# A change to a kernel

A Trainium2 kernel in raw Bass. Each change is traced through the code before it is run; then its result is given, and at the end why.

## The inputs

The reference program's inputs, by name, type and shape:

~~~text
x: float32 [8, 128, 512]
itok_B_9_3973: int32 [8]
condB_codebook: float32 [8]
L0_cond_conv_w: float32 [1, 1, 5]
L0_ffn_w_gate: float32 [1376, 512]
L0_ffn_w_up: float32 [1376, 512]
L0_ffn_w_down: float32 [512, 1376]
L1_cond_weight: float32 [512, 512]
L1_cond_scale_log: float32 [512, 4, 1]
L1_cond_lora_A: float32 [64, 512]
L1_cond_lora_B: float32 [512, 64]
L1_ffn_W_base: float32 [512, 512]
L1_ffn_b_base: float32 [512]
L1_ffn_lora_A: float32 [16, 8, 512]
L1_ffn_lora_B: float32 [16, 512, 8]
L1_ffn_router_W: float32 [16, 512]
L1_ffn_router_b: float32 [16]
L1_ffn_domain_prior: float32 [16]
L1_ffn_active: int32 [4]
~~~

## The kernel

This version passes the check below. Parts that the changes do not touch are left out, as marked.

~~~python
from contextlib import ExitStack
import concourse.bass as bass
from concourse import mybir
F32 = mybir.dt.float32
F32R = mybir.dt.float32r
BF16 = mybir.dt.bfloat16
I16 = mybir.dt.int16
I32 = mybir.dt.int32
ALU = mybir.AluOpType
ACT = mybir.ActivationFunctionType
AX = mybir.AxisListType
P = 128
NB, E, H = 8, 128, 512
F = 1376
KH = H // P
KF = -(-F // P)
FL = F - (KF - 1) * P
# ... lines 18 to 20 left out
NC = len(CHUNKS)
NCB = 8
NT = NCB - 1
# ... lines 24 to 27 left out
DELTA_FACTOR = LORA0_FACTOR / COPIES
NE, NACT, RK = 16, 4, 8
ZC = NACT * RK
ZL = ZC + NACT
# ... lines 32 to 38 stand in the diff
WARM_HEAD = 7
# ... lines 40 to 46 stand in the diff
SLOTS = 16
DOWN_PARTS = [(0, 3, P), (3, 3, P), (6, 2, P), (8, 2, P), (KF - 1, 1, FL)]
# ... lines 49 to 55 stand in the diff
        def sem(name):
            return ctx.enter_context(nc.semaphore(name))
        bank = [ctx.enter_context(nc.psum_tensor(f"bank{i}", [P, 512], F32)) for i in range(8)]
        bank_hT = [bank[0][:].bitcast(BF16), bank[1][:].bitcast(BF16)]
        bank_hTi = [bank[0][:].bitcast(I16), bank[1][:].bitcast(I16)]
        bank_down = bank[2]
        late = slice(HT_LATE * P, HT_LATE * P + H)
        bank_xT = [bank[6][:].bitcast(BF16)[:, 0:H]] + [bank_hT[1][:, late]] * (NB - 1)
        bank_xTi = [bank[6][:].bitcast(I16)[:, 0:H]] + [bank_hTi[1][:, late]] * (NB - 1)
        bank_x1T = bank[3]
        bank_zt = [bank[2], bank[1]]
        bank_zr = bank[3]
        bank_zs = [bank[3], bank[1]]
        bank_m = [bank[0], bank[1], bank[2], bank[3]]
        bank_ms = bank[3][:, SEL_END:SEL_END + KH * ZL]
        bank_delta = [bank[2], bank[3], bank[6], bank[7]]
        bank_cb = [bank[4], bank[5], bank[4], bank[5]]
# ... lines 73 to 79 stand in the diff
        bank_u = [bank[5], bank[7]]
        bank_y = [bank[i] for i in (4, 5, 6, 7, 2, 0, 4, 5, 6)]
        xs = sb("xs", [P, NB, H])
# ... lines 83 to 87 left out
        head_sb = sb("head_sb", [P, HEAD])
        lora_sb = head_sb[:, 0:2 * H].rearrange("p (i h) -> p i h", i=2)
        lora_a, lora_bt = lora_sb[:, 0, :], lora_sb[:, 1, :]
# ... lines 91 to 109 stand in the diff
        fold_tmp = sb("fold_tmp", [P, ZL])
        ones = sb("ones", [P, P])
        low_row = sb("low_row", [P, 1])
# ... lines 113 to 116 left out
        cbn = sb("cbn", [P, NCB])
        th = sb("th", [P, NT])
        step = sb("step", [P, NT])
        step_h = sb("step_h", [P, NT], F32R)
        step_l = sb("step_l", [P, NT])
        diag_h = sb("diag_h", [P, NB, P], F32R)
        diag_l = sb("diag_l", [P, NT, P], F32R)
# ... lines 124 to 126 left out
        cbh = sb("cbh", [P, NCB])
# ... lines 128 to 137 left out
        act_f = sb("act_f", [P, NACT])
        act_n = sb("act_n", [P, NACT])
        act8 = sb("act8", [P, NACT])
        sel_er = sb("sel_er", [P, 3 * ZC])
        sel_e = sb("sel_e", [NE, NACT])
        pr_bc = sb("pr_bc", [NE, 2, P])
        log_prior = sb("log_prior", [P, NACT])
        eps12 = sb("eps12", [P, 1])
        b_full = sb("b_full", [ZS, H])
        b_high = fr[0:ZS, 3, 3 * H:4 * H]
        b_stack = sb("b_stack", [ZS, H], F32R)
        len_f = sb("len_f", [P, NB])
        len_r = sb("len_r", [P, NB])
# ... lines 151 to 157 stand in the diff
        yrec = sb("yrec", [P, NB])
        ysilu = sb("ysilu", [P, NB])
        gate = sb("gate", [P, NB])
# ... lines 161 to 165 left out
        wsum = sb("wsum", [P, 3, len(DOWN_PARTS)])
# ... lines 167 to 194 left out
        m_s = sb("m_s", [P, KH, 2 * ZL], F32R)
        ms_h, ms_l = m_s[:, :, 0:ZL], m_s[:, :, ZL:2 * ZL]
        sel_f = sb("sel_f", [P, KH, ZL])
        zstack = wbt_flat[:, 0:NB * ZS].rearrange("p (b c) -> p b c", b=NB)
        zlt = raw[1][0:2 * ZL, 0:NB * P]
        zl = wbt_flat[:, NB * ZS:NB * (ZS + ZL)].rearrange("p (b c) -> p b c", b=NB)
        zz = wbt_flat[:, NB * (ZS + ZL):NB * (ZS + ZL + ZC)].rearrange("p (b c) -> p b c", b=NB)
        lg = sb("lg", [P, NB, NACT])
        lmax = sb("lmax", [P, NB])
        ex = sb("ex", [P, NB, NACT])
        esum = sb("esum", [P, NB])
# ... lines 206 to 212 stand in the diff
        ld_gate = [sem(f"ld_gate{k}") for k in range(KH)]
        ld_up = [sem(f"ld_up{k}") for k in range(KH)]
        ld_down = [sem(f"ld_down{i}") for i in range(len(DOWN_PARTS))]
        stored = sem("stored")
        iota_done = sem("iota_done")
        ident_done = sem("ident_done")
# ... lines 219 to 221 left out
        norm_done = sem("norm_done")
        inv_done = sem("inv_done")
# ... lines 224 to 230 stand in the diff
        sel_done = sem("sel_done")
        sel_ps = sem("sel_ps")
# ... lines 233 to 236 left out
        mask_done = sem("mask_done")
# ... lines 238 to 242 left out
        ymean_done = sem("ymean_done")
        conv_ps = sem("conv_ps")
        ycond_done = sem("ycond_done")
# ... lines 246 to 265 left out
        gate_ps = sem("gate_ps")
        gu_ps = sem("gu_ps")
        silu_done = sem("silu_done")
# ... lines 269 to 294 left out
        def _(sp):
# ... lines 296 to 299 left out
            def load_x(b):
                sp.dma_start(xs[:, b, :], x[b]).then_inc(ld_x[b], 16)
            def load_gate(k):
                sp.dma_start(raw_gate[:, k, :], gate_v[:, k, :]).then_inc(ld_gate[k], 16)
            def load_up(k):
                sp.dma_start(raw_up[:, k, :], up_v[:, k, :]).then_inc(ld_up[k], 16)
            def load_wbase(k):
                sp.dma_start(wbt[:, k, :], wbase_v[:, k, :]).then_inc(ld_wbase[k], 16)
            sp.dma_start(head_sb[:], head).then_inc(ld_head, 16)
            for k in range(KH):
                sp.dma_start(cond[:, k, :], cond_v[:, k, :]).then_inc(ld_cond[k], 16)
            sp.dma_start(rwp[:], router).then_inc(ld_router, 16)
            load_gate(0)
# ... lines 313 to 318 stand in the diff
            load_gate(3)
            load_up(0)
# ... lines 321 to 327 left out
            sp.dma_start(l1ab[:], lora1).then_inc(ld_exp, 16)
            sp.dma_start(b_full[3 * ZC:ZS, :], b_base).then_inc(ld_exp, 16)
            for b in range(5, NB):
                load_x(b)
            sp.wait_ge(cb_ps, KH)
            for i, (j0, n, rows) in enumerate(DOWN_PARTS):
                src = w_down_t[j0 * P:j0 * P + (n - 1) * P + rows, :].rearrange("(j p) h -> p j h", p=rows)
                sp.dma_start(raw_down[0:rows, j0:j0 + n, :], src).then_inc(ld_down[i], 16)
            for n, (b, h0, h1) in enumerate(RESULTS):
                sp.wait_ge(res_done, n + 1)
                sp.dma_start(out[b, :, h0:h1], xs[:, b, h0:h1]).then_inc(stored, 16)
# ... lines 339 to 345 stand in the diff
            pool.memset(ones[:], 1.0).then_inc(iota_done, 1)
            pool.wait_ge(iota_done, 3)
            pool.tensor_scalar(low_row[:], part[:], float(2 * ZC), None, ALU.is_ge).then_inc(rows_done, 1)
            pool.tensor_scalar(tmp_row[:], part[:], float(3 * ZC), None, ALU.is_equal).then_inc(rows_done, 1)
            pool.wait_ge(rows_done, 2)
            pool.tensor_tensor(low_row[:], low_row[:], tmp_row[:], ALU.subtract).then_inc(rows_done, 1)
# ... lines 352 to 371 stand in the diff
                pool.tensor_scalar(xq_i[:, b % 2, :], xs[:, b, :], gate[:, b:b + 1], qx[:, b:b + 1],
                                   ALU.mult, ALU.mult).then_inc(xq_pool_done, 1)
            def residual_scale(b):
                pool.wait_ge(hscale_done, b + 1)
                pool.tensor_scalar(s_d[:, b:b + 1], harow[:, b:b + 1], w127[:, 2:3], None, ALU.mult).then_inc(sd_done, 1)
# ... lines 377 to 384 left out
        def _(act):
            act.preload_act_table_set("natural_log_exp_and_others")
            act.wait_ge(ld_head, 16)
            act.activation(scl_inv[:], slog, ACT.Exp, scale=-1.0).then_inc(inv_done, 1)
            act.activation(scl[:], slog, ACT.Exp).then_inc(scl_done, 1)
            def scaled_weight(k):
                act.wait_ge(inv_done, 1)
                act.wait_ge(ld_cond[k], 16)
                for g in range(KH):
                    c = slice(g * GROUP, (g + 1) * GROUP)
                    ins = act.activation(cond[:, k, c], cond[:, k, c], ACT.Copy, scale=scl_inv[:, k, g:g + 1])
# ... lines 396 to 404 stand in the diff
                               scale=DELTA_FACTOR).then_inc(delta_done, 1)
            act.wait_ge(ident_done, 2)
# ... lines 407 to 422 left out
            for k in range(KH):
# ... lines 424 to 431 left out
                if k == 1:
                    delta_out(2)
                    act.wait_ge(eps_done, 3)
                    act.wait_ge(ld_router, 16)
# ... lines 436 to 440 left out
            def rounded_chunk(i, c):
# ... lines 442 to 447 left out
                act.activation(tern_i[:, n % 2, 0:KH * w].rearrange("p (k f) -> p k f", k=KH),
                               src[:, :, f0:f0 + w], ACT.Copy, scale=winv[:, i:i + 1]).then_inc(tern_int, 1)
            def x_evacuate(b):
# ... lines 451 to 453 left out
                act.activation(xq_t[:, b % 2, :, :], bank_xTi[b].rearrange("p (k e) -> p k e", k=KH),
                               ACT.Copy).then_inc(xt_done, 1)
            def conv_out(g):
                b0, b1 = GROUPS[g]
                act.wait_ge(conv_ps, g + 1)
                act.activation(ycond[:, b0:b1], bank_conv[g][:, 0:b1 - b0], ACT.Copy).then_inc(ycond_done, 1)
            def gate_silu(g):
                b0, b1 = GROUPS[g]
                act.wait_ge(ysafe_done, g + 1)
                act.activation(ysilu[:, b0:b1], ysafe[:, b0:b1], ACT.Silu).then_inc(ysilu_done, 1)
            def m_copy(k):
# ... lines 465 to 467 left out
                act.activation(m_full[:, k, :], bank_m[k][:], ACT.Copy).then_inc(mfull_done, 1)
            def m_high(k):
                act.wait_ge(mfull_done, k + 1)
                act.activation(m_h[:, k, :], m_full[:, k, :], ACT.Copy).then_inc(mh_done, 1)
# ... lines 472 to 483 left out
            def weight_sum_down(i):
                j0, n, rows = DOWN_PARTS[i]
                act.wait_ge(ld_down[i], 16)
                weight_sum(2, i, raw_down[0:rows, j0:j0 + n, :], rows)
            def rounded_down(i):
# ... lines 489 to 491 left out
                act.activation(tern_i[0:rows, i % 2, 0:n * H].rearrange("p (k f) -> p k f", k=n),
                               raw_down[0:rows, j0:j0 + n, :], ACT.Copy,
                               scale=winv[0:rows, 2:3]).then_inc(tern_int, 1)
            def silu_chunk(b, c):
# ... lines 496 to 500 left out
                act.activation(silu[:, n % 2, 0:w], bank_g[n % 2][:, 0:w], ACT.Silu,
                               scale=s_g[:, b:b + 1]).then_inc(silu_done, 1)
            def hidden_round(b):
# ... lines 504 to 506 left out
                act.activation(h_i[:, b % 2, :], hbuf[b % 2], ACT.Copy,
                               scale=hq[:, b:b + 1]).then_inc(hint_done, 1)
            def hidden_evacuate(b):
                for half, (j0, j1) in enumerate(((0, HT_EARLY), (HT_EARLY, KF - 1))):
# ... lines 511 to 516 left out
                    if half == 1:
                        act.activation(h_t[0:FL, b % 2, KF - 1, :], src[0:FL, (j1 - j0) * P:(j1 - j0 + 1) * P],
                                       ACT.Copy).then_inc(ht_done, 1)
                    act.activation(h_t[:, b % 2, j0:j1, :],
                                   src[:, 0:(j1 - j0) * P].rearrange("p (j e) -> p j e", e=P),
                                   ACT.Copy).then_inc(ht_done, 1)
            def x1_high(b):
                act.wait_ge(x1t_ps, b + 1)
                if b == 0:
                    act.wait_ge(tern_out, 2 * NC + len(DOWN_PARTS))
                act.activation(x1t_h[:, b, :, :], bank_x1T[:].rearrange("p (k e) -> p k e", k=KH),
                               ACT.Copy).then_inc(x1h_done, 1)
            for b in range(NB + 3):
                if b == 3:
                    gate_silu(2)
                if b < NB:
                    silu_chunk(b, 0)
                if b >= 4:
                    x1_high(b - 3)
# ... lines 536 to 547 stand in the diff
                    silu_chunk(b, 1)
                if b == 0:
# ... lines 550 to 556 stand in the diff
                                   ACT.Copy).then_inc(msh_done, 1)
                if 1 <= b <= NB:
# ... lines 559 to 561 left out
                if 1 <= b < NB - 1:
                    x_evacuate(b + 1)
                    if b + 1 in CONV_WITH_XT:
                        conv_out(CONV_WITH_XT[b + 1])
# ... lines 566 to 577 stand in the diff
                if b == 3:
                    x1_high(0)
# ... lines 580 to 584 left out
            for half in range(2):
                act.wait_ge(zlt_ps, half + 1)
                act.activation(zlt[:, 4 * half * P:4 * (half + 1) * P], bank_zt[half][0:2 * ZL, :],
                               ACT.Copy).then_inc(zlt_done, 1)
            act.wait_ge(lmax_done, 1)
            act.activation(ex[:], lg[:], ACT.Exp).then_inc(ex_done, 1)
            for i in range(2):
                act.wait_ge(zt_ps, i + 1)
                act.activation(zt[:, 4 * i:4 * i + 4, :], bank_zs[i][0:ZS, :].rearrange("p (b e) -> p b e", b=4),
                               ACT.Copy).then_inc(zt_done, 1)
        @block.tensor
        def _(pe):
# ... lines 597 to 604 left out
            pe.wait_ge(ld_head, 16)
            lora_delta(0)
            lora_delta(1)
            def weight_total(i, dst, parts):
                pe.wait_ge(wsum_done[i], parts)
                if i == 0:
                    pe.wait_ge(delta_done, KH)
                    pe.wait_ge(iota_done, 5)
                elif i == 1:
                    pe.wait_ge(wtot_read, 1)
                else:
                    pe.wait_ge(b_full_done, 1)
                pe.matmul(dst, ones[:], wsum[:, i, 0:parts], start=True, stop=True).then_inc(wtot_ps, 1)
            def selection(k):
                if k == 0:
                    pe.wait_ge(sel_done, 2)
                    pe.wait_ge(ld_exp, 32)
# ... lines 622 to 627 left out
                else:
                    for i in range(2):
                        mm = pe.matmul(bank_sel[:, KH * ZL + i * NACT:KH * ZL + (i + 1) * NACT], pr_bc[:, i, :],
                                       sel_e[:], start=True, stop=True)
                    mm.then_inc(sel_ps, 1)
            def codebook(k):
                if k >= 2:
                    pe.wait_ge(value_done, k - 1)
                for n, t in enumerate(T_ORDER):
                    if k == 0:
                        pe.wait_ge(diag_done, 2 * (n + 1))
                    i = NT * k + n
                    pe.wait_ge(mask_done, i + 1)
                    pe.matmul(bank_cb[k][:], diag_h[:, t, :], mask[i % SLOTS], start=(n == 0), stop=False)
                    mm = pe.matmul(bank_cb[k][:], diag_l[:, t, :], mask[i % SLOTS], start=False, stop=(n == NT - 1))
                    if n < NT - 1:
                        mm.then_inc(mask_used, 1)
                mm.then_inc(cb_ps, 1)
            def fold(o, k):
# ... lines 647 to 650 left out
                mm = pe.matmul(bank_m[k][:], cond[:, o, k * P:(k + 1) * P], wbt[:, o, :],
                               start=(o == 0), stop=(o == KH - 1))
                if o == KH - 1:
                    mm.then_inc(fold_ps, 1)
            def b_rows():
                pe.wait_ge(mfull_done, 3)
                pe.wait_ge(sel_done, 2)
                pe.wait_ge(ld_exp, 32)
# ... lines 659 to 666 stand in the diff
                          stop=True).then_inc(conv_ps, 1)
            def last_fold(k):
                if k == 0:
                    pe.wait_ge(sel_read, 2)
                for o in range(KH):
                    mm = pe.matmul(bank_ms[:, k * ZL:(k + 1) * ZL], cond[:, o, k * P:(k + 1) * P],
                                   sel_f[:, o, :], start=(o == 0), stop=(o == KH - 1))
                if k == KH - 1:
                    mm.then_inc(ms_ps, 1)
# ... lines 676 to 682 left out
            weight_total(0, bank_total[0], KH)
# ... lines 684 to 686 left out
            conv(0)
# ... lines 688 to 690 left out
            def x_transposes(b):
                pe.wait_ge(*((xq_done, b + 1) if b < 2 else (xq_pool_done, b - 1)))
                pe.wait_ge(ident_done, 2)
                if b == 0:
                    pe.wait_ge(ycond_done, 1)
# ... lines 696 to 699 left out
                if b in CONV_WITH_XT:
                    conv(CONV_WITH_XT[b])
                for k in range(KH):
                    mm = pe.transpose(bank_xT[b][:, k * P:(k + 1) * P], xq_bits[:, b % 2, k * P:(k + 1) * P],
                                      ident_b[:])
                mm.then_inc(xt_ps, 1)
            def last_columns(dst, high, low):
                for k in range(KH):
                    if k < KH - 1:
                        pe.matmul(dst[0:2 * ZL, :], m_s[:, k, :], high(k), start=(k == 0), stop=False)
                    pe.matmul(dst[0:ZL, :], m_s[:, k, 0:ZL], low(k), start=False, stop=False)
                return pe.matmul(dst[0:2 * ZL, :], m_s[:, KH - 1, :], high(KH - 1), start=False, stop=True)
            def gate_up(b, c):
# ... lines 713 to 717 left out
                    pe.wait_ge(tern_out, NC + c + 1)
                if n == 0:
# ... lines 720 to 725 stand in the diff
                mm.then_inc(gate_ps, 1)
                if n >= 2:
                    pe.wait_ge(hmul_done, n - 1)
                for k in range(KH):
                    mm = pe.matmul(bank_u[n % 2][:, 0:w], xq_t[:, b % 2, k, :], tern_u[:, k, f0:f0 + w],
                                   start=(k == 0), stop=(k == KH - 1))
                mm.then_inc(gu_ps, 1)
            def hidden_transposes(b):
                pe.wait_ge(hint_done, b + 1)
                for half, (j0, j1) in enumerate(((0, HT_EARLY), (HT_EARLY, KF))):
# ... lines 736 to 739 left out
                    for j in range(j0, j1):
                        rows = P if j < KF - 1 else FL
                        mm = pe.transpose(bank_hT[half][0:rows, (j - j0) * P:(j - j0 + 1) * P],
                                          h_bits[:, b % 2, j * P:j * P + rows], ident_b[:])
                    mm.then_inc(ht_ps, 1)
            def down(b):
# ... lines 746 to 750 left out
                firsts = [part[0] for part in DOWN_PARTS]
                for j in range(KF):
# ... lines 753 to 755 left out
                    mm = pe.matmul(bank_down[:], h_t[0:rows, b % 2, j, :], tern_d[0:rows, j, :],
                                   start=(j == 0), stop=(j == KF - 1))
                mm.then_inc(down_ps, 1)
            def x1_transposes(b):
                pe.wait_ge(x1_done, b + 1)
                if b == 0:
                    pe.wait_ge(msl_done, 1)
# ... lines 763 to 769 stand in the diff
                pe.wait_ge(x1l_done, b0 + 4)
                if half == 0:
# ... lines 772 to 776 left out
            def z_rows():
                pe.wait_ge(zlt_done, 2)
                pe.wait_ge(rows_done, 8)
                for b in range(NB):
                    mm = pe.matmul(bank_zr[:, b * ZL:(b + 1) * ZL], zlt[:, b * P:(b + 1) * P],
                                   fold_two[0:2 * ZL, :], start=True, stop=True)
                mm.then_inc(zl_ps, 1)
            def layer1(n_res):
                b, h0, h1 = RESULTS[n_res]
                if b < 4:
                    n = chunk_no(NB - 1, NC - 1) - (1 if b // 2 != (NC * NB - 1) % 2 else 0)
                    pe.wait_ge(silu_done, n + 1)
# ... lines 789 to 812 left out
            for b in range(NB):
                gate_up(b, 0)
                if b == 0:
                    fold(KH - 1, 2)
                if b == 1:
# ... lines 818 to 824 stand in the diff
                if b >= 4:
                    x1_transposes(b - 3)
# ... lines 827 to 832 stand in the diff
                if b == 2:
                    last_fold(1)
# ... lines 835 to 839 left out
                if b == 0:
                    x_transposes(1)
# ... lines 842 to 847 stand in the diff
                    x1_transposes(0)
                if b >= 2:
# ... lines 850 to 863 left out
            z_rows()
            layer1(4)
# ... lines 866 to 872 stand in the diff
                if n >= 6:
                    layer1(n)
                experts(n)
        @block.vector
        def _(dve):
# ... lines 878 to 881 left out
                dve.wait_ge(dve_chain, links[0])
            dve.memset(wsum[:], 0.0).then_inc(eps_done, 1)
# ... lines 884 to 891 stand in the diff
            link(dve.reciprocal(cbm[:, 2:3], cbm[:, 1:2]))
            dve.tensor_scalar(cbh[:], cb, cbm[:, 2:3], 0.5, ALU.mult, ALU.mult)
            link(dve.tensor_scalar(cbn[:], cb, cbm[:, 2:3], None, ALU.mult))
            dve.tensor_tensor(th[:], cbh[:, 0:NT], cbh[:, 1:NCB], ALU.add)
            link(dve.tensor_tensor(step[:], cbn[:, 1:NCB], cbn[:, 0:NT], ALU.subtract))
# ... lines 897 to 899 left out
            dve.tensor_tensor(step_l[:], step[:], step_h[:].bitcast(F32), ALU.subtract).then_inc(step_done, 1)
            dve.wait_ge(inv_done, 1)
            link(dve.tensor_scalar(inv_part[:], scl_inv[:], DELTA_FACTOR, None, ALU.mult))
# ... lines 903 to 922 left out
            def masks(k, n0=0, n1=NT):
                for n in range(n0, n1):
                    i = NT * k + n
                    if i >= SLOTS:
                        used = i - SLOTS
                        dve.wait_ge(*((cb_ps, used // NT + 1) if used % NT == NT - 1 else
                                      (mask_used, used // NT * (NT - 1) + used % NT + 1)))
                    dve.tensor_scalar(mask[i % SLOTS], cond[:, k, :], t(T_ORDER[n]), None, ALU.is_gt)\
                        .then_inc(mask_done, 1)
            def value(k):
                dve.wait_ge(scl_done, 1)
                dve.wait_ge(cb_ps, k + 1)
                dve.wait_ge(mask_done, NT * (k + 1))
                v = cond[:, k, :].rearrange("p (g i) -> p g i", g=KH)
                dve.scalar_tensor_tensor(v, bank_cb[k][:].rearrange("p (g i) -> p g i", g=KH), cbn[:, 0:1],
                                         scl[:, k, :].unsqueeze(2).broadcast_to([P, KH, GROUP]),
                                         ALU.add, ALU.mult).then_inc(value_done, 1)
            def w_eff(k):
                dve.wait_ge(delta_done, min(k + 2, KH))
                dve.wait_ge(value_done, k + 1)
                dve.tensor_tensor(cond[:, k, :], cond[:, k, :], delta[:, k, :], ALU.add).then_inc(weff_done, 1)
            def lengths():
                dve.tensor_copy(act_f[:], act_i)
                link(dve.tensor_copy(len_f[:], len_i))
                dve.tensor_scalar(act_n[:], act_f[:], 0.0, float(NE), ALU.is_lt, ALU.mult)
                link(dve.reciprocal(len_r[:], len_f[:]))
            def selectors():
                link(dve.tensor_tensor(act_f[:], act_f[:], act_n[:], ALU.add))
                link(dve.tensor_scalar(act_f[:], act_f[:], 0.0, float(NE - 1), ALU.max, ALU.min))
                link(dve.tensor_scalar(act8[:], act_f[:], float(RK), None, ALU.mult))
                dve.wait_ge(iota_done, 4)
                act8_rep = act8[:].unsqueeze(2).broadcast_to([P, NACT, RK])
                for i in range(3):
                    dve.tensor_tensor(sel_er[:, i * ZC:(i + 1) * ZC].rearrange("p (a r) -> p a r", a=NACT),
                                      pick[:], act8_rep, ALU.is_equal)
                dve.tensor_tensor(sel_e[:], part[0:NE, 0:1].broadcast_to([NE, NACT]), act_f[0:NE, :],
                                  ALU.is_equal).then_inc(sel_done, 1)
            def x_sum(b):
                dve.wait_ge(ld_x[b], 16)
                link(dve.scalar_tensor_tensor(junk[:], t_iota[:], len_f[:, b:b + 1], xs[:, b, :], ALU.is_lt,
                                              ALU.mult, accum_out=ysum[:, b:b + 1]))
            def y_mean(g):
                o = slice(*GROUPS[g])
                dve.tensor_tensor(ymean[:, o], ysum[:, o], len_r[:, o], ALU.mult).then_inc(ymean_done, 1)
            def y_safe(g):
                o = slice(*GROUPS[g])
                dve.wait_ge(ycond_done, g + 1)
# ... lines 970 to 975 stand in the diff
                o = slice(*GROUPS[g])
                dve.wait_ge(ysilu_done, g + 1)
                link(dve.tensor_tensor(gate[:, o], ysilu[:, o], yrec[:, o], ALU.mult))
            def weight_scale(i, src):
                dve.wait_ge(wtot_ps, i + 1)
                dve.tensor_reduce(wtot[:, i:i + 1], src, AX.X, ALU.add).then_inc(wtot_read, 1)
                dve.wait_ge(wtot_read, i + 1)
                link(dve.tensor_scalar(wscale[:, i:i + 1], wtot[:, i:i + 1], 1.0 / NW, EPS, ALU.mult, ALU.max))
                link(dve.tensor_scalar(w127[:, i:i + 1], wscale[:, i:i + 1], 1.0 / QMAX, None, ALU.mult))
                dve.reciprocal(winv[:, i:i + 1], wscale[:, i:i + 1]).then_inc(winv_done, 1)
                dve.wait_ge(winv_done, i + 1)
            def ternary(i, dst, src, n_before, rows=P, rounded_by_act=0):
                n = src.shape[1] * src.shape[2]
                tmp = tern_i[0:rows, n_before % 2, 0:n].rearrange("p (k f) -> p k f", k=src.shape[1])
                if rounded_by_act:
                    dve.wait_ge(tern_int, rounded_by_act)
                else:
                    if n_before >= 1:
                        dve.wait_ge(tern_out, n_before)
                    link(dve.tensor_scalar(tmp, src, winv[0:rows, i:i + 1], None, ALU.mult))
                dve.tensor_scalar(dst, tmp, 1.0, -1.0, ALU.min, ALU.max).then_inc(tern_out, 1)
            def x_max(b0, b1):
                link(dve.tensor_reduce(rmax[:, b0:b1], xs[:, b0:b1, :], AX.X, ALU.max, apply_absolute_value=True))
            def ternary_chunk(i, c, rounded_by_act=0):
                f0, w = CHUNKS[c]
                ternary(i, (tern_g, tern_u)[i][:, :, f0:f0 + w], (raw_gate, raw_up)[i][:, :, f0:f0 + w],
                        i * NC + c, rounded_by_act=rounded_by_act)
            def x_scales(b0, b1):
                o = slice(b0, b1)
                link(dve.tensor_tensor(arow[:, o], rmax[:, o], gate[:, o], ALU.mult))
                link(dve.tensor_scalar(arow[:, o], arow[:, o], EPS, None, ALU.max))
                link(dve.reciprocal(qx[:, o], arow[:, o]))
                dve.tensor_scalar(s_g[:, o], arow[:, o], w127[:, 0:1], None, ALU.mult)
                dve.tensor_scalar(s_u[:, o], arow[:, o], w127[:, 1:2], None, ALU.mult)
                dve.tensor_scalar(qx[:, o], qx[:, o], QMAX, None, ALU.mult).then_inc(qx_done, 1)
                links_x[0] += 1
                dve.wait_ge(qx_done, links_x[0])
            def x_quantise(b):
                dve.tensor_scalar(xq_i[:, b % 2, :], xs[:, b, :], gate[:, b:b + 1], qx[:, b:b + 1],
                                  ALU.mult, ALU.mult).then_inc(xq_done, 1)
# ... lines 1016 to 1022 left out
            masks(1, 3)
            w_eff(0)
            normalise(2)
# ... lines 1026 to 1048 stand in the diff
            ternary_chunk(0, 2, rounded_by_act=3)
# ... lines 1050 to 1057 stand in the diff
                    .then_inc(sel_read, 1)
                dve.tensor_copy(lg[:, 0:2, :], bank_sel[:, KH * ZL:KH * ZL + 2 * NACT]
# ... lines 1060 to 1064 left out
            def stacked_b():
                dve.wait_ge(b_full_done, 1)
                dve.wait_ge(ld_exp, 32)
                dve.wait_ge(rows_done, 5)
                link(dve.tensor_copy(b_high, b_full[:]))
                link(dve.tensor_scalar(b_full[:], b_full[:], low_row[0:ZS, :], None, ALU.mult))
                dve.scalar_tensor_tensor(b_stack[:], b_high.bitcast(F32), sign_row[0:ZS, :], b_full[:],
                                         ALU.mult, ALU.add).then_inc(b_done, 1)
                link(dve.tensor_tensor(log_prior[:], lg[:, 0, :], lg[:, 1, :], ALU.add))
            def ternary_down(i):
                j0, n, rows = DOWN_PARTS[i]
                ternary(2, tern_d[0:rows, j0:j0 + n, :], raw_down[0:rows, j0:j0 + n, :], 2 * NC + i,
                        rows, rounded_by_act=2 * NC + 1 + DOWN_BY_ACT.index(i) if i in DOWN_BY_ACT else 0)
            def hidden_chunk(b, c):
                n = chunk_no(b, c)
                f0, w = CHUNKS[c]
                dve.wait_ge(silu_done, n + 1)
# ... lines 1082 to 1085 left out
                dve.tensor_tensor(hs, bank_u[n % 2][:, 0:w], silu[:, n % 2, 0:w], ALU.mult)\
# ... lines 1087 to 1089 left out
            def hidden_scale(b):
                o = slice(b, b + 1)
                link(dve.tensor_reduce(hred[:, o], hmax[:, b % 2, :], AX.X, ALU.max))
                link(dve.tensor_scalar(harow[:, o], hred[:, o], s_u[:, o], EPS, ALU.mult, ALU.max))
                link(dve.reciprocal(hrec[:, o], harow[:, o]))
                dve.tensor_scalar(hq[:, o], hrec[:, o], QMAX, s_u[:, o], ALU.mult, ALU.mult)\
                    .then_inc(hscale_done, 1)
            def residual(b):
                o = slice(b, b + 1)
                dve.wait_ge(sd_done, b + 1)
                dve.wait_ge(down_ps, b + 1)
                dve.scalar_tensor_tensor(xs[:, b, :], bank_down[:], s_d[:, o], xs[:, b, :],
                                         ALU.mult, ALU.add).then_inc(x1_done, 1)
            def x1_low(b):
                dve.wait_ge(x1h_done, b + 1)
# ... lines 1105 to 1128 stand in the diff
                    x1_low(b - 3)
                if b < NB:
                    hidden_chunk(b, 1)
# ... lines 1132 to 1138 stand in the diff
                if b == 3:
                    dve.wait_ge(msh_done, 1)
                    dve.tensor_tensor(ms_l, bank_ms.rearrange("p (k c) -> p k c", k=KH),
                                      ms_h.bitcast(F32), ALU.subtract).then_inc(msl_done, 1)
# ... lines 1143 to 1153 stand in the diff
                    ternary_down(4)
                    x_max(5, NB)
                if b == 3:
# ... lines 1157 to 1166 left out
            link(dve.tensor_copy(zl[:], bank_zr[:, 0:NB * ZL].rearrange("p (b c) -> p b c", b=NB)))
            link(dve.tensor_tensor(lg[:], zl[:, :, ZC:ZL], log_prior[:].unsqueeze(1).broadcast_to([P, NB, NACT]),
                                   ALU.add))
            link(dve.tensor_reduce(lmax[:], lg[:], AX.X, ALU.max))
            dve.tensor_tensor(lg[:], lg[:], lmax[:].unsqueeze(2).broadcast_to([P, NB, NACT]),
                              ALU.subtract).then_inc(lmax_done, 1)
            dve.wait_ge(ex_done, 1)
            link(dve.tensor_reduce(esum[:], ex[:], AX.X, ALU.add))
            link(dve.reciprocal(esum[:], esum[:]))
            link(dve.tensor_tensor(alpha[:], ex[:], esum[:].unsqueeze(2).broadcast_to([P, NB, NACT]), ALU.mult))
            for a in range(NACT):
                ins = dve.tensor_tensor(zz[:, :, a * RK:(a + 1) * RK], zl[:, :, a * RK:(a + 1) * RK],
                                        alpha[:, :, a:a + 1].broadcast_to([P, NB, RK]), ALU.mult)
            link(ins)
            link(dve.tensor_copy(zz_h[:], zz[:]))
            dve.memset(zstack[:, :, 3 * ZC:ZS], 1.0)
            high = zz_h[:].bitcast(F32)
            dve.tensor_copy(zstack[:, :, 0:ZC], high)
            dve.tensor_copy(zstack[:, :, 2 * ZC:3 * ZC], high)
            dve.tensor_tensor(zstack[:, :, ZC:2 * ZC], zz[:], high, ALU.subtract).then_inc(zs_done, 1)
            for n, (b, h0, h1) in enumerate(RESULTS):
                dve.wait_ge(y_ps, n + 1)
                dve.tensor_tensor(xs[:, b, h0:h1], bank_y[n][:, h0:h1], xs[:, b, h0:h1],
                                  ALU.add).then_inc(res_done, 1)
def kernel(x, itok_B_9_3973, condB_codebook, L0_cond_conv_w, L0_ffn_w_gate, L0_ffn_w_up, L0_ffn_w_down,
           L1_cond_weight, L1_cond_scale_log, L1_cond_lora_A, L1_cond_lora_B, L1_ffn_W_base, L1_ffn_b_base,
           L1_ffn_lora_A, L1_ffn_lora_B, L1_ffn_router_W, L1_ffn_router_b, L1_ffn_domain_prior, L1_ffn_active):
    import numpy as np
# ... lines 1195 to 1205 stand in the diff
        "w_up_t": n(L0_ffn_w_up).T,
        "w_down_t": n(L0_ffn_w_down).T,
        "cond_w": n(L1_cond_weight),
        "w_base_t": n(L1_ffn_W_base).T,
        "b_base": np.tile(n(L1_ffn_b_base).reshape(1, H), (2, 1)),
        "lora1": np.stack([n(L1_ffn_lora_A).reshape(NE * RK, H),
# ... lines 1212 to 1217 stand in the diff
    for name, a in layout.items():
        a = np.ascontiguousarray(a)
        arrays[f"in_{name}"] = a
        args[name] = nc.dram_tensor(f"in_{name}", a.shape, mybir.dt.from_np(a.dtype), kind="ExternalInput").ap()
# ... lines 1222 to 1225 left out
~~~

## The check

Each version is built for the chip and then run in the instruction-level simulator with its race detector on. The run must end, and the outputs must be finite and agree with the reference within bounds. A version can fail by a data race, a semaphore race, a deadlock, NaN or inf, wrong values, a read of memory that it has not written, or a refusal by the build. The simulator fills memory that was never written with NaN and refuses most reads of bytes that still belong to an earlier tile.

## Change 1, to the kernel above

~~~diff
--- before.py
+++ after.py
@@ -32,7 +32,7 @@
 ZS = 3 * ZC + 2
 SEL_END = KH * ZL + 2 * NACT
 TAPS = 5
-SMALL = NCB + TAPS + NB + NACT
+SMALL = NCB + NB + NACT
 NW = float(F * H)
 QMAX = 127.0
 EPS = 1e-5
@@ -40,7 +40,7 @@
 HALF = TAPS // 2
 HEAD = 2 * H + SMALL + KH * KH
 GROUPS = [(0, 2), (2, 5), (5, NB)]
-CONV_WITH_XT = {1: 1, 3: 2}
+CONV_WITH_XT = {3: 2}
 TINY_SQUARE = 1e-36
 STAND_IN = 1e-15
 T_ORDER = (3, 1, 5, 0, 2, 4, 6)
@@ -49,7 +49,7 @@
 RESULTS = [(b, 0, H) for b in range(NB - 1)] + [(NB - 1, 0, H // 2), (NB - 1, H // 2, H)]
 DOWN_BY_ACT = (0, 2, 3, 4)
 def build(nc, x, head, w_gate_t, w_up_t, w_down_t, cond_w, w_base_t, b_base,
-          lora1, router, out):
+          lora1, router, conv_band, out):
     with ExitStack() as ctx:
         def sb(name, shape, dt=F32):
             return ctx.enter_context(nc.sbuf_tensor(name, shape, dt))
@@ -73,7 +73,7 @@
         bank_sel = bank[3]
         bank_b = bank[2]
         conv0 = (HT_LATE * P + H) // 2
-        bank_conv = [bank[6][:, conv0:conv0 + NB], bank[1][:, conv0:conv0 + NB], bank[1][:, conv0:conv0 + NB]]
+        bank_conv = [bank[6][:, 512 - NB:512], bank[4][:, 512 - NB:512], bank[1][:, conv0:conv0 + NB]]
         bank_total = [bank[7][:, 0:KH], bank[7][:, 0:KH], bank[2][:, 0:len(DOWN_PARTS)]]
         bank_warm = bank[4]
         bank_g = [bank[4], bank[6]]
@@ -91,19 +91,17 @@
         small_sb = head_sb[:, 2 * H:2 * H + SMALL]
         slog = head_sb[:, 2 * H + SMALL:HEAD].rearrange("p (k g) -> p k g", k=KH)
         cb = small_sb[:, 0:NCB]
-        cw = small_sb[:, NCB:NCB + TAPS]
-        len_i = small_sb[:, NCB + TAPS:NCB + TAPS + NB].bitcast(I32)
-        act_i = small_sb[:, NCB + TAPS + NB:SMALL].bitcast(I32)
+        len_i = small_sb[:, NCB:NCB + NB].bitcast(I32)
+        act_i = small_sb[:, NCB + NB:SMALL].bitcast(I32)
         l1ab = sb("l1ab", [NE * RK, 2, H])
         l1a, l1b = l1ab[:, 0, :], l1ab[:, 1, :]
         rwp = sb("rwp", [NE, H + 2])
         rw, pr = rwp[:, 0:H], rwp[:, H:H + 2]
         t_iota = sb("t_iota", [P, H])
-        diff = sb("diff", [P, P + TAPS - 1])
+        diff = sb("diff", [P, P])
         pick = sb("pick", [P, NACT, RK])
         part = sb("part", [P, 1])
-        shifts = sb("shifts", [P, P + TAPS - 1])
-        ident = shifts[:, HALF:HALF + P]
+        ident = sb("ident", [P, P])
         warm = sb("warm", [P, H], BF16)
         ident_b = sb("ident_b", [P, P], BF16)
         fold_two = sb("fold_two", [P, ZL])
@@ -151,7 +149,6 @@
         ysum = sb("ysum", [P, NB])
         ymean = sb("ymean", [P, NB])
         band = sb("band", [P, P])
-        band_part = sb("band_part", [P, P])
         ycond = sb("ycond", [P, NB])
         ytiny = sb("ytiny", [P, NB])
         ysafe = sb("ysafe", [P, NB])
@@ -206,7 +203,7 @@
         alpha = sb("alpha", [P, NB, NACT])
         zz_h = diag_l[:].rearrange("p t c -> p (t c)")[:, 0:NB * ZC].rearrange("p (b c) -> p b c", b=NB)
         zt = diag_h[0:ZS, :, :]
-        ld_head, ld_exp, ld_router = sem("ld_head"), sem("ld_exp"), sem("ld_router")
+        ld_head, ld_exp, ld_router, ld_band = sem("ld_head"), sem("ld_exp"), sem("ld_router"), sem("ld_band")
         ld_cond = [sem(f"ld_cond{k}") for k in range(KH)]
         ld_wbase = [sem(f"ld_wbase{k}") for k in range(KH)]
         ld_x = [sem(f"ld_x{b}") for b in range(NB)]
@@ -224,7 +221,6 @@
         step_done = sem("step_done")
         b_full_done = sem("b_full_done")
         rows_done = sem("rows_done")
-        band_done = sem("band_done")
         delta_done = sem("delta_done")
         scl_done = sem("scl_done")
         diag_done = sem("diag_done")
@@ -313,6 +309,7 @@
             load_wbase(0)
             load_x(0)
             load_x(1)
+            sp.dma_start(band[:], conv_band).then_inc(ld_band, 16)
             load_gate(1)
             load_gate(2)
             load_wbase(1)
@@ -339,7 +336,7 @@
             sp.wait_ge(stored, 16 * len(RESULTS))
         @block.gpsimd
         def _(pool):
-            pool.iota(diff[:], [[-1, P + TAPS - 1]], HALF, 1, allow_small_or_imprecise_dtypes=True).then_inc(iota_done, 1)
+            pool.iota(diff[:], [[-1, P]], 0, 1, allow_small_or_imprecise_dtypes=True).then_inc(iota_done, 1)
             pool.iota(pick[:], [[0, NACT], [-1, RK]], 0, 1, allow_small_or_imprecise_dtypes=True).then_inc(iota_done, 1)
             pool.iota(part[:], [[0, 1]], 0, 1, allow_small_or_imprecise_dtypes=True).then_inc(iota_done, 1)
             pool.iota(t_iota[:], [[1, H]], 0, 0, allow_small_or_imprecise_dtypes=True).then_inc(iota_done, 1)
@@ -352,20 +349,10 @@
             pool.wait_ge(rows_done, 3)
             pool.tensor_scalar(sign_row[:], low_row[:], -2.0, 1.0, ALU.mult, ALU.add).then_inc(rows_done, 1)
             pool.tensor_scalar(two_row[:], part[:], float(3 * ZC), 1.0, ALU.is_lt, ALU.add).then_inc(rows_done, 1)
-            pool.tensor_scalar(fold_two[:], diff[:, HALF:HALF + ZL], 0.0, None, ALU.is_equal).then_inc(rows_done, 1)
-            pool.tensor_scalar(fold_tmp[:], diff[:, HALF:HALF + ZL], float(ZL), None, ALU.is_equal).then_inc(rows_done, 1)
+            pool.tensor_scalar(fold_two[:], diff[:, 0:ZL], 0.0, None, ALU.is_equal).then_inc(rows_done, 1)
+            pool.tensor_scalar(fold_tmp[:], diff[:, 0:ZL], float(ZL), None, ALU.is_equal).then_inc(rows_done, 1)
             pool.wait_ge(rows_done, 7)
             pool.tensor_tensor(fold_two[:], fold_two[:], fold_tmp[:], ALU.add).then_inc(rows_done, 1)
-            pool.wait_ge(ld_head, 16)
-            pool.wait_ge(ident_done, 1)
-            pool.wait_ge(mask_done, NT * KH)
-            pool.tensor_scalar(band[:], shifts[:, 0:P], cw[:, 0:1], None, ALU.mult).then_inc(band_done, 1)
-            for i in range(1, TAPS):
-                pool.wait_ge(band_done, 2 * i - 1)
-                pool.tensor_scalar(band_part[:], shifts[:, i:i + P], cw[:, i:i + 1], None, ALU.mult)\
-                    .then_inc(band_done, 1)
-                pool.wait_ge(band_done, 2 * i)
-                pool.tensor_tensor(band[:], band[:], band_part[:], ALU.add).then_inc(band_done, 1)
             def x_quantise(b):
                 pool.wait_ge(qx_done, 2 if b < GROUPS[2][0] else 3)
                 pool.wait_ge(xt_ps, b - 1)
@@ -396,9 +383,9 @@
                 ins.then_inc(condn_done, 1)
             scaled_weight(0)
             def diagonals(i):
-                act.activation(diag_h[:, i, :], ident, ACT.Copy,
+                act.activation(diag_h[:, i, :], ident[:], ACT.Copy,
                                scale=step_h[:, i:i + 1].bitcast(F32)).then_inc(diag_done, 1)
-                act.activation(diag_l[:, i, :], ident, ACT.Copy, scale=step_l[:, i:i + 1]).then_inc(diag_done, 1)
+                act.activation(diag_l[:, i, :], ident[:], ACT.Copy, scale=step_l[:, i:i + 1]).then_inc(diag_done, 1)
             def delta_out(k):
                 act.wait_ge(*((norm_done, k + 1) if k < KH - 1 else (delta_ps, KH)))
                 act.activation(delta[:, k, :], bank_delta[k][:], ACT.Copy,
@@ -536,12 +523,11 @@
                 if b == 0:
                     rounded_chunk(1, 2)
                 if b == 1:
-                    gate_silu(1)
                     act.wait_ge(b_ps, 1)
                     act.wait_ge(rows_done, 5)
                     act.activation(b_full[0:3 * ZC, :], bank_b[0:3 * ZC, :], ACT.Copy,
                                    scale=two_row[0:3 * ZC, :]).then_inc(b_full_done, 1)
-                    weight_sum_down(1)
+                    weight_sum_down(2)
                 if b == 2:
                     rounded_down(0)
                 if b < NB:
@@ -550,7 +536,8 @@
                     for k in range(KH):
                         m_copy(k)
                 if b == 1:
-                    weight_sum_down(2)
+                    weight_sum_down(3)
+                    weight_sum_down(4)
                 if b == 3:
                     act.wait_ge(ms_ps, 1)
                     act.activation(ms_h, bank_ms.rearrange("p (k c) -> p k c", k=KH),
@@ -566,12 +553,11 @@
                 if b < NB:
                     silu_chunk(b, 2)
                 if b == 0:
+                    conv_out(1)
                     x_evacuate(1)
-                    conv_out(1)
                     weight_sum_down(0)
-                if b == 1:
-                    weight_sum_down(3)
-                    weight_sum_down(4)
+                    gate_silu(1)
+                    weight_sum_down(1)
                 if b == 2:
                     rounded_down(3)
                     rounded_down(4)
@@ -659,8 +645,10 @@
                 pe.matmul(bank_b[0:3 * ZC, :], sel_er[:], l1b, start=True, stop=True).then_inc(b_ps, 1)
             def conv(g):
                 pe.wait_ge(ymean_done, g + 1)
+                if g == 1:
+                    pe.wait_ge(silu_done, 1)
                 if g == 0:
-                    pe.wait_ge(band_done, 2 * TAPS - 1)
+                    pe.wait_ge(ld_band, 16)
                     pe.wait_ge(delta_done, KH)
                 b0, b1 = GROUPS[g]
                 pe.matmul(bank_conv[g][:, 0:b1 - b0], band[:], ymean[:, b0:b1], start=True,
@@ -720,6 +708,8 @@
                     pe.wait_ge(value_done, KH)
                 if n >= 2:
                     pe.wait_ge(silu_done, n - 1)
+                if n == 4:
+                    pe.wait_ge(ycond_done, 2)
                 for k in range(KH):
                     mm = pe.matmul(bank_g[n % 2][:, 0:w], xq_t[:, b % 2, k, :], tern_g[:, k, f0:f0 + w],
                                    start=(k == 0), stop=(k == KH - 1))
@@ -763,7 +753,7 @@
                 else:
                     pe.wait_ge(x1l_done, b)
                 for k in range(KH):
-                    mm = pe.transpose(bank_x1T[:, k * P:(k + 1) * P], xs[:, b, k * P:(k + 1) * P], ident)
+                    mm = pe.transpose(bank_x1T[:, k * P:(k + 1) * P], xs[:, b, k * P:(k + 1) * P], ident[:])
                 mm.then_inc(x1t_ps, 1)
             def z_logits(half):
                 b0 = 4 * half
@@ -818,7 +808,6 @@
                     selection(0)
                     selection(1)
                 if b == 2:
-                    weight_total(2, bank_total[2], len(DOWN_PARTS))
                     last_fold(0)
                 if b == 3:
                     last_fold(3)
@@ -827,6 +816,7 @@
                 gate_up(b, 1)
                 if b == 0:
                     fold(KH - 1, 3)
+                    conv(1)
                 if b == 1:
                     selection(2)
                     selection(3)
@@ -842,6 +832,7 @@
                     b_rows()
                 if b == 1:
                     selection(KH)
+                    weight_total(2, bank_total[2], len(DOWN_PARTS))
                 if b == 2:
                     last_fold(2)
                 if b == 3:
@@ -866,7 +857,7 @@
             layer1(5)
             pe.wait_ge(zs_done, 1)
             for b in range(NB):
-                mm = pe.transpose(bank_zs[b // 4][0:ZS, (b % 4) * P:(b % 4 + 1) * P], zstack[:, b, :], ident)
+                mm = pe.transpose(bank_zs[b // 4][0:ZS, (b % 4) * P:(b % 4 + 1) * P], zstack[:, b, :], ident[:])
                 if b % 4 == 3:
                     mm.then_inc(zt_ps, 1)
             for n in range(len(RESULTS)):
@@ -884,8 +875,8 @@
             dve.memset(warm[:], 0.0).then_inc(eps_done, 1)
             dve.memset(eps12[:], 1e-12).then_inc(eps_done, 1)
             dve.wait_ge(iota_done, 1)
-            dve.tensor_scalar(shifts[:], diff[:], 0.0, None, ALU.is_equal).then_inc(ident_done, 1)
-            dve.tensor_scalar(ident_b[:], diff[:, HALF:HALF + P], 0.0, None, ALU.is_equal).then_inc(ident_done, 1)
+            dve.tensor_scalar(ident[:], diff[:], 0.0, None, ALU.is_equal).then_inc(ident_done, 1)
+            dve.tensor_scalar(ident_b[:], diff[:], 0.0, None, ALU.is_equal).then_inc(ident_done, 1)
             dve.wait_ge(ld_head, 16)
             link(dve.tensor_reduce(cbm[:, 0:1], cb, AX.X, ALU.max, apply_absolute_value=True))
             link(dve.tensor_scalar(cbm[:, 1:2], cbm[:, 0:1], 1e-8, None, ALU.max))
@@ -970,6 +961,8 @@
                 link(dve.tensor_tensor(ytiny[:, o], ycond[:, o], ycond[:, o], ALU.mult))
                 link(dve.tensor_scalar(ytiny[:, o], ytiny[:, o], TINY_SQUARE, STAND_IN, ALU.is_lt, ALU.mult))
                 dve.tensor_tensor(ysafe[:, o], ycond[:, o], ytiny[:, o], ALU.add).then_inc(ysafe_done, 1)
+            def y_reciprocal(g):
+                o = slice(*GROUPS[g])
                 dve.wait_ge(ysafe_done, g + 1)
                 link(dve.reciprocal(yrec[:, o], ysafe[:, o]))
             def gates(g):
@@ -1026,23 +1019,24 @@
             value(1)
             w_eff(1)
             masks(2)
+            lengths()
             normalise(3)
             masks(3, 0, 4)
             value(2)
             weight_scale(0, bank_total[0])
             masks(3, 4)
             w_eff(2)
-            lengths()
             x_sum(0)
             x_sum(1)
             y_mean(0)
-            ternary_chunk(0, 0, rounded_by_act=1)
+            x_max(0, 2)
             value(3)
             w_eff(3)
+            ternary_chunk(0, 0, rounded_by_act=1)
+            y_safe(0)
             weight_scale(1, bank_total[1])
             ternary_chunk(0, 1, rounded_by_act=2)
-            y_safe(0)
-            x_max(0, 2)
+            y_reciprocal(0)
             gates(0)
             x_scales(0, 2)
             x_quantise(0)
@@ -1050,8 +1044,10 @@
             ternary_chunk(1, 0, rounded_by_act=4)
             x_quantise(1)
             x_sum(2)
+            x_sum(3)
             ternary_chunk(1, 1, rounded_by_act=5)
-            x_sum(3)
+            x_sum(4)
+            y_mean(1)
             def selection_out():
                 dve.wait_ge(sel_ps, 1)
                 dve.tensor_copy(sel_f[:], bank_sel[:, 0:KH * ZL].rearrange("p (k c) -> p k c", k=KH))\
@@ -1105,24 +1101,19 @@
                 dve.tensor_tensor(x1t_l[:, b, :, :], bank_x1T[:].rearrange("p (k e) -> p k e", k=KH),
                                   x1t_h[:, b, :, :].bitcast(F32), ALU.subtract).then_inc(x1l_done, 1)
             for b in range(NB + 3):
-                if b == 1:
-                    y_safe(1)
                 if b < NB:
                     hidden_chunk(b, 0)
                 if b == 0:
                     ternary_chunk(1, 2, rounded_by_act=6)
-                    x_sum(4)
-                    y_mean(1)
                     selectors()
                     dve.wait_ge(lp_done, 1)
                     dve.tensor_copy(pr_bc[:], pr.unsqueeze(2).broadcast_to([NE, 2, P])).then_inc(sel_done, 1)
                 if b == 1:
-                    gates(1)
-                    x_scales(2, 5)
+                    x_sum(5)
                 if b == 2:
-                    weight_scale(2, bank_total[2])
                     ternary_down(0)
                 if b == 3:
+                    y_reciprocal(2)
                     gates(2)
                     x_scales(5, NB)
                 if b >= 4:
@@ -1132,7 +1123,8 @@
                 if b == 0:
                     x_max(2, 5)
                 if b == 1:
-                    x_sum(5)
+                    x_sum(6)
+                    x_sum(7)
                 if b == 2:
                     ternary_down(1)
                     ternary_down(2)
@@ -1143,11 +1135,15 @@
                 if b < NB:
                     hidden_chunk(b, 2)
                     hidden_scale(b)
+                if b == 0:
+                    y_safe(1)
+                    y_reciprocal(1)
+                    gates(1)
+                    x_scales(2, 5)
                 if b == 1:
                     selection_out()
-                    x_sum(6)
-                    x_sum(7)
                     y_mean(2)
+                    weight_scale(2, bank_total[2])
                 if b == 2:
                     y_safe(2)
                     ternary_down(3)
@@ -1195,11 +1191,16 @@
     import concourse.bacc as bacc
     from concourse.bass_utils import run_bass_kernel_spmd
     n = np.asarray
+    taps = n(L0_cond_conv_w).reshape(TAPS)
+    conv_band = np.zeros((P, P), taps.dtype)
+    for i in range(TAPS):
+        e = np.arange(max(0, HALF - i), min(P, P + HALF - i))
+        conv_band[e + i - HALF, e] = taps[i]
     layout = {
         "x": n(x),
         "head": np.concatenate([
             np.tile(np.concatenate([n(L1_cond_lora_A), n(L1_cond_lora_B).T], axis=1), (P // RANK0, 1)),
-            np.tile(np.concatenate([n(condB_codebook), n(L0_cond_conv_w).reshape(TAPS),
+            np.tile(np.concatenate([n(condB_codebook),
                                     n(itok_B_9_3973).view(np.float32), n(L1_ffn_active).view(np.float32)]), (P, 1)),
             n(L1_cond_scale_log).reshape(KH, P, KH).transpose(1, 0, 2).reshape(P, KH * KH)], axis=1),
         "w_gate_t": n(L0_ffn_w_gate).T,
@@ -1212,6 +1213,7 @@
                            n(L1_ffn_lora_B).transpose(0, 2, 1).reshape(NE * RK, H)], axis=1),
         "router": np.concatenate([n(L1_ffn_router_W), n(L1_ffn_domain_prior).reshape(NE, 1),
                                   n(L1_ffn_router_b).reshape(NE, 1)], axis=1),
+        "conv_band": conv_band,
     }
     nc = bacc.Bacc("TRN2", target_bir_lowering=False, num_devices=1)
     arrays, args = {}, {}
~~~

### Trace

1. Hunks in order.
- SMALL drops TAPS (25 to 20); CONV_WITH_XT loses `1: 1`; `build` gains `conv_band`.
- `bank_conv[0]` moves to bank 6 columns 504:512, `bank_conv[1]` to bank 4 columns 504:512; entry 2 stays in bank 1.
- head_sb slices shift; `diff` is [P, P]; `ident` is its own tensor; shifts, band_part and band_done go.
- `ld_band` and a DMA into `band` appear on SP.
- Pool loses the band arithmetic and its three waits.
- ACT: conv_out(1), gate_silu(1) and the down sums move.
- PE: conv(1) goes after gate_up(0,1) and fold(3,3); gate n == 4 waits `ycond_done` 2; weight_total(2) moves to b == 1.
- DVE: `lengths`, x sums, y_safe, the split-off y_reciprocal, gates(1) and weight_scale(2) move.
- Host: builds conv_band and drops the taps from head.

2. Head layout. The host concatenates codebook 8, lengths 8, active 4, total 20 = SMALL. `len_i` is 8:16 and `act_i` is 16:20, so they meet the host order; slog starts at 2H+20 on both sides through SMALL. The argument key "conv_band" matches the parameter name. The call to build is left out.

3. Does the host band equal the old one? Old: diff[p,j] = p - j + 2, shifts is 1 at j = p + 2, and band[p,e] sums taps[i] where i + e = p + 2, so p = e + i - 2. New: `conv_band[e + i - HALF, e] = taps[i]`. For i=0, e runs 2..127, rows 0..125; for i=4, e runs 0..125, rows 2..127. Values and edges agree. The DMA writes band before conv(0) through `pe.wait_ge(ld_band, 16)`, a full 16, which the Trainium skill says means all data landed. Later convs follow that wait in PE order.

4. Identity and fold. New diff[p,j] = p - j with base 0; ident is 1 at p = j, ident_b likewise. fold_two read diff from column HALF, where the value was p - j; it now reads from 0 with the same value. ACT diagonals wait `ident_done` 2, and later PE transposes lie behind x_transposes(0)'s `pe.wait_ge(ident_done, 2)`.

5. Removed Pool waits: does anything after them need `mask_done`, `ld_head` or `ident_done`? The following Pool work, x_quantise, waits `qx_done` 2 and `xt_ps`. qx_done 2 comes from DVE x_scales(2,5), after DVE waited the x loads and computed gate. Those semaphores carry the order without the removed ones.

6. conv(0) in bank 6. It waits `delta_done` KH, so ACT has read bank_delta[2]. The result sits at fp32 columns 504:506. x_transposes(0) writes bf16 0:512 of the same bank, fp32 0:256, but only after `ycond_done` 1, when ACT has finished reading. gate n=1, also bank 6, follows in PE order.

7. conv(1) in bank 4, the sharp place. bank_g[0] is bank 4, used by n=0, 2, 4. conv(1) waits `silu_done` 1, so the ACT read of n=0 is over; it writes columns 504:507. gate n=2 then starts a new group in bank 4. Does its start destroy the conv values? The Trainium skill's PSUM page says first_mm clears bits over the bank, not data, and unwritten bytes stay readable. Data survives if chunk 2 is at most 504 wide. CHUNKS is left out; three chunks cover 1376, and no printed line makes the last exceed 504.

8. Who reads it, and can PE write bank 4 meanwhile? ACT runs `conv_out(1)` after silu_chunk(0,2), which consumes gate n=2. The next PE write to bank 4 is n=4, held by `pe.wait_ge(ycond_done, 2)`. n=3 goes to bank 6 and up matmuls to banks 5 and 7. So no bank collision with ACT there. DVE reads only bank_u in hidden_chunk.

9. Cycle test, b=0. DVE before the loop: x_sum(4), y_mean(1) gives ymean_done 2 with ld_x[4] needed, and that load is on SP ahead of the printed 5..7 loads (lines left out). PE: gate_up(0,1) needs tern_out 5, which DVE gives before y_mean(1); fold(3,3); conv(1) needs silu_done 1, given by ACT first in its loop. ACT: silu(0,0), rounded(1,2), silu(0,1), m_copy 0..3 needing fold_ps 4 (fold(3,3) precedes conv(1)), silu(0,2), conv_out(1), x_evacuate(1), weight_sum_down(0), gate_silu(1). DVE: hidden chunks, hidden_scale(0), y_safe(1) needing ycond_done 2, then ysafe_done 2 releases gate_silu(1), ysilu_done 2 releases gates(1). x_evacuate(1) needs PE x_transposes(1), whose xq_done 2 was given before the loop. ld_down[0] waits only cb_ps KH on SP. No backward edge appears.

10. b=1. ACT does silu(1,0), b_full copy, sum 2, silu(1,1), sums 3 and 4: five sums with 0 and 1 from b=0. PE weight_total(2) comes after selection(KH), past gate_up(1,1), needing 5 sums and b_full_done 1. ACT reaches sum 4 without weight_total. Its bank 2 write follows the ACT read of bank_b through b_full_done. DVE weight_scale(2) at the end of b=1 waits wtot_ps 3 and reads bank 2. down(0) is the next bank 2 writer; it uses tern_d, which DVE makes after weight_scale(2), though its waits are left out. rounded_down(0) at b=2 needs the third winv, already ahead.

11. Prologue on DVE. ternary_chunk(0,0) now follows value(3), and y_safe(0) precedes weight_scale(1). value(3) needs cb_ps 4, with masks(3,4) already issued. y_safe(0) needs ACT conv_out(0); could ACT first stand at rounded_chunk(1,0), which needs the second winv? Those ACT calls are left out; rounded(0,0) and (0,1) need only winv 1, and nothing printed forces the bad order. t_iota for x_sum(0) is covered: weight_scale(0) waits PE's weight_total(0), which waited `iota_done` 5.

12. Moved DVE reads. lengths runs after the ld_head wait and its len_f and len_r go through link before x_sum and y_mean. x_max(0,2) precedes x_scales(0,2) after ld_x waits in x_sum. x_max(2,5) at b=0 precedes x_scales(2,5). y_reciprocal waits `ysafe_done` g+1 itself and links before gates, so splitting it loses no ordering; g=2 runs at b=3 before gates(2). conv(2) still rides x_transposes(3), with ymean_done 3 from b=1.

13. Weighing. No certain fault is found. Residual risks are unseen ACT prologue order (a deadlock) and left-out lines. The riskiest new access is ACT's read of bank 4 columns 504:507 across gate n=2; `pe.wait_ge(ycond_done, 2)` at n == 4 closes its later side and silu_chunk(0,2) before conv_out(1) its earlier side. The forecast is a pass.

Verdict before the run: it passes the check (chance of passing: 80 in 100).

### Result

The version passed the check.

## Why change 1 passed

A near version failed with a data race:

~~~text
PsumBankConflict: PSUM bank conflict (core 0): Activation READ(bank6) and the earlier PE WRITE(bank6) both use PSUM bank 6, partitions 0-31, and nothing orders them: the earlier instruction is PE instruction #106 and engine Activation is only synchronized with PE instructions through #101.
Prior Instruction I-708 :  PE Matmult wait:S[ymean_done]>=2 out=[dt.float32@bank6_set+504:[[512, 128], [1, 3]]] in=[dt.float32@ymean_set+2:[[8, 128], [1, 3]], dt.float32@band_set:[[128, 128], [1, 128]]] start_tensor_calc=True stop_tensor_calc=True tile_size=(128, 128) tile_position=(0, 0)  update:S[conv_ps]++1
[cut]
~~~

From that version to this one:

~~~diff
--- before.py
+++ after.py
@@ -74,5 +74,5 @@
         bank_b = bank[2]
         conv0 = (HT_LATE * P + H) // 2
-        bank_conv = [bank[6][:, 512 - NB:512], bank[6][:, 512 - NB:512], bank[1][:, conv0:conv0 + NB]]
+        bank_conv = [bank[6][:, 512 - NB:512], bank[4][:, 512 - NB:512], bank[1][:, conv0:conv0 + NB]]
         bank_total = [bank[7][:, 0:KH], bank[7][:, 0:KH], bank[2][:, 0:len(DOWN_PARTS)]]
         bank_warm = bank[4]
@@ -534,5 +534,4 @@
                     silu_chunk(b, 1)
                 if b == 0:
-                    conv_out(1)
                     for k in range(KH):
                         m_copy(k)
@@ -555,4 +554,5 @@
                     silu_chunk(b, 2)
                 if b == 0:
+                    conv_out(1)
                     x_evacuate(1)
                     weight_sum_down(0)
@@ -646,4 +646,6 @@
             def conv(g):
                 pe.wait_ge(ymean_done, g + 1)
+                if g == 1:
+                    pe.wait_ge(silu_done, 1)
                 if g == 0:
                     pe.wait_ge(ld_band, 16)
@@ -707,5 +709,5 @@
                 if n >= 2:
                     pe.wait_ge(silu_done, n - 1)
-                if n == 3:
+                if n == 4:
                     pe.wait_ge(ycond_done, 2)
                 for k in range(KH):
@@ -814,6 +816,6 @@
                 gate_up(b, 1)
                 if b == 0:
+                    fold(KH - 1, 3)
                     conv(1)
-                    fold(KH - 1, 3)
                 if b == 1:
                     selection(2)
@@ -1120,5 +1122,4 @@
                     hidden_chunk(b, 1)
                 if b == 0:
-                    y_safe(1)
                     x_max(2, 5)
                 if b == 1:
@@ -1136,4 +1137,5 @@
                     hidden_scale(b)
                 if b == 0:
+                    y_safe(1)
                     y_reciprocal(1)
                     gates(1)
~~~

The change could most easily have broken where `conv(1)` shares a PSUM bank with a gate chunk. Four things keep it right: `bank[4][:, 512 - NB:512]`, `pe.wait_ge(silu_done, 1)` under `if g == 1`, `pe.wait_ge(ycond_done, 2)` at `n == 4`, and the place of `conv_out(1)` after `silu_chunk(b, 2)`.

The near version put `conv(1)` in bank 6 with no `silu_done` wait. Its printed matmul, I-708, waits only `ymean_done>=2` and writes bank 6 from column 504. The conflicting read is likely `silu_chunk(0, 1)` on `bank_g[1]`, bank 6; the message does not name it. #101 to #106 fits: last gate matmul, four up matmuls, then `conv(1)`.

Disjoint columns do not help. The Trainium skill's PSUM page says that two engines on one bank and quadrant collide at any address, and the message names partitions 0-31.

In bank 4 the earlier ACT reader is `silu_chunk(0, 0)`, finished once `silu_done` is 1. The next bank 4 writer, gate n=2, is ordered against `conv_out(1)` because ACT runs `silu_chunk(0, 2)` first. Gate n=4 waits for `ycond_done` 2. The values survive n=2 because a starting matmul clears bits over the bank but not data in columns it does not write (skill page).

The trace in hindsight. The forecast was right. Steps 7 and 8 decided it: they test `conv(1)` against bank 4's readers and writers on both sides, and give the `silu_done`, ACT-order and `ycond_done` reasons; the near run bears only on the first, a write that does not wait for its bank's pending reader.



Step 7 rested on the left-out CHUNKS for a last chunk of at most 504 columns. The right outputs settle that the conv values survived in the simulator. Step 9 took the `fold_ps` need of `m_copy` from left-out lines. Step 11 left the ACT prologue order open, and the finished run settles that it does not deadlock there. Step 10 left the `down(0)` waits unseen; the pass with the race detector on shows no fault in that run. Behaviour on a chip is not run.

To carry over. When a small matmul result is moved into spare columns of a PSUM bank that another engine reads, check that the write is ordered against that bank's pending reader and that each later writer is ordered against the result's own reader: in each pair either the writer waits for that reader, or the reader is ordered after the writer and the writer leaves that reader's columns alone; disjoint columns give no order.
